# A change to a kernel

A Trainium2 kernel in raw Bass for eight cores. Each change is traced through the code before it is run; then its result is given, and at the end why.

## The kernel

This version passes the check below. Parts that the changes do not touch are left out, as marked.

~~~python
from contextlib import ExitStack
import concourse.bass as bass
from concourse import mybir
ALU = mybir.AluOpType
ACT = mybir.ActivationFunctionType
AX = mybir.AxisListType
F32 = mybir.dt.float32
F32R = mybir.dt.float32r
I32 = mybir.dt.int32
CORES = 8
P = 128
R = 512 // CORES
H = 1024
KT = H // P
KH = KT // 2
NF = 8
NPAIR = 6
NG = NF // 2
NE = NF + 2
D1, D2, DC = 512, 256, 16
BANK = 512
SQ = 32
HALVES = ((0, KH), (KH, KH))
QUARTERS = ((0, KH), (KT, KH), (KH, KH), (KT + KH, KH))
def by_rows(layer, parts):
# ... lines 26 to 41 stand in the diff
SEL_N1, SEL_N2, SEL_A1, SEL_O1, SEL_Z, SEL_T1, SEL_T2 = range(7)
N_SEL = 7
EXTRA_ROWS = 16
LO_AT = 32
EK = LO_AT + EXTRA_ROWS
X_BIAS, X_WD = 0, H
X_W = X_WD + D1
# ... lines 49 to 65 stand in the diff
        def place(name, shape, dt, at=None):
            size = 4
            for n in shape[1:]:
                size *= n
            if at is None:
                at = used[0]
                used[0] += (size + 31) // 32 * 32
            return nc.alloc_sbuf_tensor_at(name, shape, dt, offset=at)
# ... lines 74 to 78 left out
        w_raw = place("w_raw", [P, RAW_RING, UNIT], F32, at_ring)
        w_lo = place("w_lo", [P, RAW_RING, UNIT], F32R, at_ring)
        w_hi = place("w_hi", [P, HI_RING, UNIT], F32R)
# ... lines 82 to 86 left out
        e_rows = [place(f"e_rows{g}", [P, H], F32, at_rows[g]) for g in range(NG)]
        rest = e_rows[0]
        or1 = place("or1", [P, 2, KT, 2, R], F32R)
        entries = place("entries", [P, KT, NE, R], F32)
        rows_a = place("rows_a", [P, H], F32)
        rows_b = place("rows_b", [P, H], F32, at_rows[2])
        t_rows = place("t_rows", [P, H], F32)
        at_st = area(3 * KT * 2 * R * 4)
        and2 = place("and2", [P, KT, 2, R], F32R, at_st)
# ... lines 96 to 102 stand in the diff
        con = place("con", [P, C_COLS], F32)
        w3_sb = place("w3_sb", [R, D2], F32)
        y_terms = place("y_terms", [R, D2], F32)
        y = place("y", [R, SQ], F32)
# ... lines 107 to 138 stand in the diff
        tps = [ctx.enter_context(nc.psum_tensor(f"tps{i}", [P, KT, P], F32)) for i in range(2)]
        def halved(h):
            return slice(h * KH, (h + 1) * KH)
        sums = [[t[:, h * KH:h * KH + KH // 2, :].rearrange("p k (j b) -> p (k j) b", j=2) for h in range(2)] for t in tps]
        ident = con[:, C_IDENT:C_IDENT + P]
        half_sum = con[:, C_SUM:C_SUM + R]
        field_no = con[:, C_FIELD_NO:C_FIELD_NO + NF]
        pair_fields = ints_f[:, I_FIELD + 2:I_FIELD + NF]
        n0, n1 = ints_f[:, I_FIELD:I_FIELD + 1], ints_f[:, I_FIELD + 1:I_FIELD + 2]
        def sem(name):
            return ctx.enter_context(nc.semaphore(name))
        ints_in, consts_in, w3_in = sem("ints_in"), sem("consts_in"), sem("w3_in")
        extras_zero, extras_in = sem("extras_zero"), sem("extras_in")
        raw_in = [sem(f"raw_in{i}") for i in range(RAW_RING)]
        hi_set, lo_set, unit_used = sem("hi_set"), sem("lo_set"), sem("unit_used")
        extras_hi, extras_lo = sem("extras_hi"), sem("extras_lo")
# ... lines 155 to 170 stand in the diff
        block = ctx.enter_context(nc.Block())
        @block.sync
        def _(sp):
            sp.dma_start(ints_i[:], ints).then_inc(ints_in, 16)
# ... lines 175 to 187 stand in the diff
            sp.wait_ge(stored_second, 16)
        @block.gpsimd
        def _(pool):
# ... lines 191 to 197 stand in the diff
            def bank(a, b):
                return acc[a][:, b * BANK:(b + 1) * BANK]
            def part_of(x, part, k0):
                return lambda i: x[:, part, k0 + i, :]
# ... lines 202 to 218 stand in the diff
                for k in range(h * KH, (h + 1) * KH):
                    ins = pe.transpose(tp[:, k, :], rows[:, k * P:(k + 1) * P], ident)
                ins.then_inc(done, 1)
            def summed_transposes(dst, rows, done):
                for k in range(KH):
                    ins = pe.matmul(dst[:, k, :], rows[:, k * P:(k + 1) * P], half_sum, start=True, stop=True)
                ins.then_inc(done, 1)
            def busy(n):
                for _ in range(n):
# ... lines 228 to 242 stand in the diff
                              start=h == 0 and k == 0, stop=False)
                lo_pass(u, bank(0, b), part_of(x, HI, h * KH))
                if h == 1:
# ... lines 246 to 254 stand in the diff
            for i in range(4):
                u, h, b = U_N2 + i, i // 2, i % 2
                pe.wait_ge(hid_hi, h + 1)
                hi_pass(u, bank(1, b), part_of(hid, HI, h * KH))
                lo_pass(u, bank(1, b), part_of(hid, HI, h * KH))
                if i == 0:
# ... lines 261 to 270 stand in the diff
                u, q, b = U_A1 + i, i // 2, i % 2
                xs, k0 = and1[q % 2], q // 2 * KH
                pe.wait_ge(slot_hi, 2 * q + 2)
# ... lines 274 to 279 stand in the diff
                hi_pass(u, bank(0, b), part_of(xs, LO, k0), q == 3).then_inc(unit_used, 1)
            for b in range(2):
                bias(bank(1, b), BANK, b, SEL_O1)
            for i in range(8):
                u, q, b = U_O1 + i, i // 2, i % 2
                pe.wait_ge(slot_hi, 9 + q % 2)
                pe.wait_ge(slot_lo, 9 + q % 2)
                xs = both_of(or1[:, q % 2], q // 2 * KH)
                hi_pass(u, bank(1, b), xs)
                lo_pass(u, bank(1, b), xs, q == 3).then_inc(unit_used, 1)
# ... lines 290 to 294 left out
            for i in range(4):
# ... lines 296 to 298 left out
                xs = both_of(and2, h * KH)
                hi_pass(u, bank(0, b), xs)
                lo_pass(u, bank(0, b), xs).then_inc(unit_used, 1)
                if i in (1, 2):
# ... lines 303 to 354 stand in the diff
                act.activation(rows[:, cols], acc[a][:, cols], func).then_inc(ready, 1)
            def entry_hi(dst, entry, tiles, ready):
                act.copy(dst, entries[:, tiles, bass.ds(entry, 1), :]).then_inc(ready, 1)
# ... lines 358 to 386 stand in the diff
            weights_hi(6)
            act.wait_ge(hid_tp, 1)
            act.copy(hid[:, HI, halved(0), :], tps[0][:, halved(0), :]).then_inc(hid_hi, 1)
            read_out(rows_a, 0, 1, ACT.Relu, U_N1 + 4, n1_rows)
            weights_hi(7)
# ... lines 392 to 399 stand in the diff
            act.wait_ge(t_set[0], 1)
            for j in range(2):
                entry_hi(halves_of(and1[0])[:, halved(0), j:j + 1, :], slot[2 * j], halved(0), slot_hi)
            read_out(t_rows, 1, 1, ACT.Tanh, U_N2 + 4, n2_rows)
            for j in range(2):
                entry_hi(halves_of(and1[1])[:, halved(0), j:j + 1, :], slot[2 * j + 1], halved(0), slot_hi)
# ... lines 406 to 419 left out
            for h in range(2):
                act.wait_ge(and_tp, h + 1)
                act.copy(and2[:, halved(h), HI, :], sums[0][h]).then_inc(and_hi, 1)
                weights_hi(20 + h)
            for u in range(22, U_A2 + 2):
                weights_hi(u)
            for b in range(2):
                if b == 0:
# ... lines 428 to 452 stand in the diff
        def _(dve):
            links = [0]
            def link(ins):
                links[0] += 1
# ... lines 457 to 465 stand in the diff
            def halves_of(x, part):
# ... lines 467 to 541 stand in the diff
            dve.wait_ge(hid_hi, 1)
            dve.tensor_tensor(hid[:, LO, halved(0), :], tps[0][:, halved(0), :], hid[:, HI, halved(0), :].bitcast(F32),
                              ALU.subtract).then_inc(hid_lo, 1)
            weights_lo(7)
# ... lines 546 to 554 stand in the diff
                    entry_lo(halves_of(and1[g], LO)[:, halved(h), j:j + 1, :], halves_of(and1[g], HI)[:, halved(h), j:j + 1, :],
                             slot[2 * j + g], halved(h), slot_lo)
            and_lo_part(0, 0)
            and_lo_part(1, 0)
            dve.wait_ge(t_tp, 2)
            dve.tensor_copy(entries[:, halved(1), NF:NE, :].rearrange("p k j b -> p k (j b)"), tps[1][:, halved(1), :]).then_inc(t_set[1], 1)
# ... lines 561 to 572 left out
            for h in range(2):
                dve.wait_ge(and_hi, h + 1)
                dve.tensor_tensor(and2[:, halved(h), LO, :], sums[0][h], and2[:, halved(h), HI, :].bitcast(F32),
                                  ALU.subtract).then_inc(and_lo, 1)
                weights_lo(20 + h)
            weights_lo(22)
            add_rest(NG)
            for u in range(23, U_A2 + 4):
                weights_lo(u)
            for h in range(2):
                dve.wait_ge(or_hi, h + 1)
                dve.scalar_tensor_tensor(out=or2[:, halved(h), LO, :], in0=sums[1][h], scalar=0.0,
# ... lines 585 to 616 stand in the diff
            dve.transpose(y_row[:], y[:]).then_inc(y_set, 1)
def kernel(**inputs):
    import numpy as np
    import concourse.bacc as bacc
    from concourse.bass_utils import run_bass_kernel_spmd
    a = {n: np.asarray(v) for n, v in inputs.items()}
    tables = [a[f"tbl_{f}"] for f in range(NF)]
# ... lines 624 to 633 stand in the diff
    for kind, row, n in ((SEL_O1, B_O1, 1), (SEL_Z, B_A2, 2), (SEL_Z, B_O2, 1), (SEL_T1, B_T1, 1), (SEL_T2, B_T2, 1)):
        times[row, kind, 0] = n
    biases = np.zeros((EXTRA_ROWS, H), np.float32)
    for row, b in ((B_N1, rec["bn1"]), (B_N2, rec["bn2"]), (B_A1, rec["ba1"]), (B_O1, rec["bo1"]), (B_A2, rec["ba2"]),
# ... lines 638 to 648 stand in the diff
        rows = slice(c * R, (c + 1) * R)
# ... lines 650 to 661 stand in the diff
    results = run_bass_kernel_spmd(nc, in_maps, core_ids=list(range(CORES))).results
    return np.concatenate([r["out"] for r in results], axis=0)
~~~

## The check

Each version is built for the chip and then run in the instruction-level simulator with its race detector on. The run must end, and the outputs must be finite and agree with the reference within bounds. A version can fail by a data race, a semaphore race, a deadlock, NaN or inf, wrong values, a read of memory that it has not written, or a refusal by the build. The simulator fills memory that was never written with NaN and refuses most reads of bytes that still belong to an earlier tile.

## Change 1, to the kernel above

~~~diff
--- before.py
+++ after.py
@@ -26,16 +26,23 @@
     return [(layer, k, n, c, BANK) for k, n in parts for c in (0, BANK)]
 UNITS = (by_rows("n1", HALVES) + by_rows("n2", HALVES) + by_rows("a1", QUARTERS) + by_rows("o1", QUARTERS)
          + by_rows("a2", HALVES)
-         + [("o2", 0, KH, 0, BANK), ("o2", KH, KH, 0, BANK), ("o2", 0, KH, BANK, BANK), ("o2", 4, 2, BANK, BANK),
-            ("o2", 6, 2, BANK, BANK)]
-         + [("t1", 0, KH, 0, D1), ("t1", 4, 2, 0, D1), ("t1", 6, 1, 0, D1), ("t1", 7, 1, 0, D1)]
-         + [("t2", 0, D1 // P, 0, D2)])
+         + [("o2", 0, KH, 0, BANK), ("o2", 4, 2, 0, BANK), ("o2", 6, 2, 0, BANK)]
+         + [("o2", k, n, BANK, BANK) for k, n in ((0, 2), (2, 2), (4, 2), (6, 1), (7, 1))]
+         + [("t1", k, n, 0, D1) for k, n in ((0, 2), (2, 2), (4, 2), (6, 1), (7, 1))])
 N_UNIT = len(UNITS)
-FIRST = {name: [v[0] for v in UNITS].index(name) for name in ("n1", "n2", "a1", "o1", "a2", "o2", "t1", "t2")}
-U_N1, U_N2, U_A1, U_O1, U_A2, U_O2, U_T1, U_T2 = FIRST.values()
+FIRST = {name: [v[0] for v in UNITS].index(name) for name in ("n1", "n2", "a1", "o1", "a2", "o2", "t1")}
+U_N1, U_N2, U_A1, U_O1, U_A2, U_O2, U_T1 = FIRST.values()
+U_Z1 = U_O2 + 3
+DIRECT = (U_Z1 + 3, U_Z1 + 4, U_T1 + 4)
+SPLIT = [u for u in range(N_UNIT) if u not in DIRECT]
+IN_TURN = list(range(U_Z1 + 2)) + [U_Z1 + 3, U_Z1 + 4, U_Z1 + 2, U_T1, U_T1 + 1, U_T1 + 4, U_T1 + 2, U_T1 + 3]
+USED = {u: n + 1 for n, u in enumerate(IN_TURN)}
 UNIT = KH * BANK
 RAW_RING = 9
 HI_RING = 4
+T2_AT = 20
+def split_no(u):
+    return SPLIT.index(u)
 def unit_columns(u):
     return UNITS[u][2] * UNITS[u][4]
 B_N1, B_N2, B_A1, B_O1, B_A2, B_O2, B_T1, B_T2 = range(8)
@@ -49,17 +56,17 @@
 X_DENSE = X_W
 X_TIMES = X_DENSE + R
 X_COLS = X_TIMES + 2 * N_SEL
-I_IDS = 0
-I_OFFS = I_IDS + NG
-I_FIELD = I_OFFS + NG
+I_IDS, I_FIELD = 0, NF
 I_MINE = I_FIELD + NF
 I_COLS = I_MINE + 1
 C_IDENT, C_SUM = 0, P
 C_FIELD_NO = C_SUM + R
-C_SECOND = C_FIELD_NO + NF
+C_OFFS = C_FIELD_NO + NF
+C_PLACE = C_OFFS + NF
+C_SECOND = C_PLACE + NG
 C_COLS = C_SECOND + 1
 WARM_UP, BUSY_SHORT, BUSY_LONG = 36, 4, 6
-def program(nc, table, ints, consts, extras, w3, stream, out):
+def program(nc, table, ints, consts, extras, w3, stream, wt2, out):
     V = table.shape[0]
     with ExitStack() as ctx:
         used = [(nc.sbuf_base + 63) // 64 * 64]
@@ -96,7 +103,10 @@
         or2 = place("or2", [P, KT, 2, R], F32R, at_st + KT * 2 * R * 4)
         z = place("z", [P, KT, 2, R], F32R, at_st + 2 * KT * 2 * R * 4)
         extras_raw = place("extras_raw", [EK, X_COLS], F32, at_st)
-        h1 = place("h1", [P, D1 // P * 2 + 1, R], F32R)
+        or2_last = place("or2_last", [P, 2, R], F32)
+        z_last = place("z_last", [P, R], F32)
+        h1 = place("h1", [P, D1 // P, R], F32)
+        t2 = place("t2", [P, D1 // P, D2], F32)
         ex = place("ex", [EK, X_W], F32R)
         sel = place("sel", [EK, N_SEL, P], F32R)
         dense = place("dense", [EK, 2, R], F32R)
@@ -107,32 +117,43 @@
         y_row = place("y_row", [R, SQ], F32)
         ints_i = place("ints_i", [P, I_COLS], I32)
         ints_f = place("ints_f", [P, I_COLS], F32)
+        row_no = place("row_no", [P, NF], F32)
+        same = place("same", [P, 1], F32)
+        wrap = place("wrap", [P, 1], F32)
+        step = place("step", [P, 1], F32)
+        second = place("second", [P, 1], F32)
+        mine = place("mine", [P, 1], F32)
+        mine_pick = place("mine_pick", [P, NF], F32)
+        mine_row = place("mine_row", [P, 1], F32)
+        mine_idx = place("mine_idx", [P, 1], I32)
+        is_second = place("is_second", [P, NF], F32)
+        field_le0 = place("field_le0", [P, NF], F32)
+        field_le1 = place("field_le1", [P, NF], F32)
+        is_n0 = place("is_n0", [P, NF], F32)
+        is_n1 = place("is_n1", [P, NF], F32)
+        first_two = place("first_two", [P, NF], F32)
+        in_not = place("in_not", [P, NF], F32)
+        order = place("order", [P, NF], F32)
+        placed = place("placed", [P, NF], F32)
+        entry_of = place("entry_of", [P, NF], F32)
+        gathered = place("gathered", [P, NG, NF], F32)
+        picked = place("picked", [P, NG, NF], F32)
+        e_row = place("e_row", [P, NG], F32)
         e_idx = place("e_idx", [P, NG], I32)
-        slot_n0 = place("slot_n0", [P, NPAIR], F32)
-        slot_n1 = place("slot_n1", [P, NPAIR], F32)
-        slot_in = place("slot_in", [P, NPAIR], F32)
-        slot_up = place("slot_up", [P, NPAIR], F32)
-        slot_add = place("slot_add", [P, NPAIR], F32)
+        slot_is = place("slot_is", [P, NPAIR, NF], F32)
+        slot_pick = place("slot_pick", [P, NPAIR, NF], F32)
         slot_no = place("slot_no", [P, NPAIR], F32)
         slot_entry = place("slot_entry", [P, NPAIR], I32)
-        slot_is = place("slot_is", [P, NPAIR, NF], F32)
-        is_n0 = place("is_n0", [P, NF], F32)
-        is_n1 = place("is_n1", [P, NF], F32)
-        in_not = place("in_not", [P, NF], F32)
         paired = place("paired", [P, NF], F32)
-        unpaired = place("unpaired", [P, NF], F32)
         n_paired = place("n_paired", [P, 1], F32)
         count = place("count", [P, 1], F32)
         inv_count = place("inv_count", [P, 1], F32)
         used_up = place("used_up", [P, NF], F32)
         alone = place("alone", [P, NF], F32)
+        alone_pick = place("alone_pick", [P, NG, NF], F32)
         w_rest = place("w_rest", [P, NG], F32)
-        is_mine = place("is_mine", [P, NF], F32)
+        t_alone = place("t_alone", [P, NF], F32)
         t_pick = place("t_pick", [P, NF], F32)
-        t_sum = place("t_sum", [P, 1], F32)
-        same = place("same", [P, 1], F32)
-        again = place("again", [P, 1], F32)
-        t_once = place("t_once", [P, 1], F32)
         w_t = place("w_t", [P, 1], F32)
         nc.sbuf_tensor("fence", [P, used[0] - nc.sbuf_base], mybir.dt.uint8).__enter__()
         acc = [ctx.enter_context(nc.psum_tensor(f"acc{i}", [P, H], F32)) for i in range(2)]
@@ -155,16 +176,18 @@
         prep, idx_set, entry_set = sem("prep"), sem("idx_set"), sem("entry_set")
         rows_in = [sem(f"rows_in{g}") for g in range(NG)]
         rest_added = sem("rest_added")
+        t2_in = sem("t2_in")
+        x_tp, x_hi, x_lo, x_kept = sem("x_tp"), sem("x_hi"), sem("x_lo"), sem("x_kept")
         emb_tp, emb_set = sem("emb_tp"), [sem("emb_set0"), sem("emb_set1")]
-        x_hi, x_lo = sem("x_hi"), sem("x_lo")
         n1_rows, hid_tp, hid_hi, hid_lo = sem("n1_rows"), sem("hid_tp"), sem("hid_hi"), sem("hid_lo")
         n2_rows, t_tp, t_set = sem("n2_rows"), sem("t_tp"), [sem("t_set0"), sem("t_set1")]
         slot_hi, slot_lo = sem("slot_hi"), sem("slot_lo")
         a1_rows, and_tp, and_hi, and_lo = sem("a1_rows"), sem("and_tp"), sem("and_hi"), sem("and_lo")
         o1_rows, or_tp, or_hi, or_lo = sem("o1_rows"), sem("or_tp"), sem("or_hi"), sem("or_lo")
+        or_last, z_end = sem("or_last"), sem("z_end")
         z_rows, z_tp, z_hi, z_lo = sem("z_rows"), sem("z_tp"), sem("z_hi"), sem("z_lo")
         t1_rows = sem("t1_rows")
-        h1_tp, h1_hi, h1_lo, h1_pad = sem("h1_tp"), sem("h1_hi"), sem("h1_lo"), sem("h1_pad")
+        h1_tp, h1_set, t2_done = sem("h1_tp"), sem("h1_set"), sem("t2_done")
         y_zero, y_summed, y_set = sem("y_zero"), sem("y_summed"), sem("y_set")
         stored, stored_second = sem("stored"), sem("stored_second")
         HI, LO = 0, 1
@@ -175,13 +198,18 @@
             at = 0
             for u in range(N_UNIT):
                 n = unit_columns(u)
-                if u in (1, 2):
-                    sp.wait_ge(rows_in[u], 16)
                 if u >= RAW_RING:
-                    sp.wait_ge(unit_used, u - RAW_RING + 1)
+                    sp.wait_ge(unit_used, USED[u - RAW_RING])
                 sp.dma_start(w_raw[:, u % RAW_RING, 0:n],
                              stream[at:at + P * n].rearrange("(p c) -> p c", p=P)).then_inc(raw_in[u % RAW_RING], 16)
                 at += P * n
+                if u == 0:
+                    sp.wait_ge(extras_zero, 1)
+                    for row in (0, LO_AT):
+                        sp.dma_start(extras_raw[row:row + EXTRA_ROWS, :], extras).then_inc(extras_in, 16)
+                if u == T2_AT:
+                    sp.dma_start(t2[:], wt2.rearrange("(k p) n -> p k n", p=P)).then_inc(t2_in, 16)
+                    sp.dma_start(w3_sb[:], w3).then_inc(w3_in, 16)
             sp.wait_ge(y_set, 1)
             sp.dma_start(out[0:SQ, :].rearrange("b o -> o b"), y_row[0:1, :]).then_inc(stored, 16)
             sp.wait_ge(stored, 16)
@@ -191,7 +219,12 @@
             pool.memset(extras_raw[0:LO_AT, :], 0.0).then_inc(extras_zero, 1)
             pool.wait_ge(idx_set, 1)
             for g in range(NG):
-                pool.indirect_dma_start(e_rows[g][:], None, table, bass.IndirectOffsetOnAxis(ap=e_idx[:, g:g + 1], axis=0),
+                if g == 1:
+                    pool.wait_ge(idx_set, 2)
+                if g > 0:
+                    pool.wait_ge(raw_in[g], 16)
+                idx = e_idx[:, g:g + 1] if g > 0 else mine_idx[:]
+                pool.indirect_dma_start(e_rows[g][:], None, table, bass.IndirectOffsetOnAxis(ap=idx, axis=0),
                                         bounds_check=V - 1, oob_is_err=False).then_inc(rows_in[g], 16)
         @block.tensor
         def _(pe):
@@ -202,17 +235,20 @@
             def both_of(x, k0):
                 return lambda i: x[:, k0 + i].rearrange("p j b -> p (j b)")
             def hi_pass(u, dst, x_of, stop=False):
-                pe.wait_ge(hi_set, u + 1)
+                pe.wait_ge(hi_set, split_no(u) + 1)
                 _, _, tiles, _, n = UNITS[u]
                 for i in range(tiles):
-                    ins = pe.matmul(dst, x_of(i), w_hi[:, u % HI_RING, i * n:(i + 1) * n], start=False, stop=stop and i == tiles - 1)
+                    ins = pe.matmul(dst, x_of(i), w_hi[:, split_no(u) % HI_RING, i * n:(i + 1) * n], start=False, stop=stop and i == tiles - 1)
                 return ins
             def lo_pass(u, dst, x_of, stop=False):
-                pe.wait_ge(lo_set, u + 1)
+                pe.wait_ge(lo_set, split_no(u) + 1)
                 _, _, tiles, _, n = UNITS[u]
                 for i in range(tiles):
                     ins = pe.matmul(dst, x_of(i), w_lo[:, u % RAW_RING, i * n:(i + 1) * n], start=False, stop=stop and i == tiles - 1)
                 return ins
+            def direct(u, dst, x, stop=False):
+                pe.wait_ge(raw_in[u % RAW_RING], 16 * (u // RAW_RING + 1))
+                return pe.matmul(dst[0:R, :], x, w_raw[:, u % RAW_RING, 0:UNITS[u][4]], start=False, stop=stop)
             def bias(dst, n, b, kind, start=True):
                 pe.matmul(dst, sel[:, kind, :], ex[:, X_BIAS + b * BANK:X_BIAS + b * BANK + n], start=start, stop=False)
             def transposes(tp, rows, h, done):
@@ -228,15 +264,18 @@
                     pe.transpose(tps[1][:, KT - 1, :], ident, ident)
             pe.wait_ge(consts_in, 16)
             busy(WARM_UP)
-            for g in range(NG):
+            def embedded(g):
                 pe.wait_ge(rows_in[g], 16)
                 for h in range(2):
-                    if g >= 2:
+                    if g > 1:
                         pe.wait_ge(emb_set[h], g - 1)
-                    transposes(tps[g % 2], e_rows[g], h, emb_tp)
+                    transposes(tps[1], e_rows[g], h, emb_tp)
+            pe.wait_ge(rows_in[0], 16)
+            for h in range(2):
+                transposes(tps[0], e_rows[0], h, x_tp)
             for i in range(4):
                 u, h, b = U_N1 + i, i // 2, i % 2
-                pe.wait_ge(x_hi, 2 * h + 2)
+                pe.wait_ge(x_hi, h + 1)
                 pe.wait_ge(hi_set, u + 1)
                 for k in range(KH):
                     pe.matmul(bank(0, b), x[:, HI, h * KH + k, :], w_hi[:, u % HI_RING, k * BANK:(k + 1) * BANK],
@@ -246,9 +285,10 @@
                     pe.wait_ge(extras_lo, 1)
                     bias(bank(0, b), BANK, b, SEL_N1, start=False)
                 if i == 3:
+                    pe.wait_ge(x_kept, 2)
                     pe.wait_ge(n1_rows, 1)
                     transposes(tps[0], rows_a, 0, hid_tp)
-                pe.wait_ge(x_lo, 2 * h + 2)
+                pe.wait_ge(x_lo, h + 1)
                 hi_pass(u, bank(0, b), part_of(x, LO, h * KH), h == 1).then_inc(unit_used, 1)
             for b in range(2):
                 bias(bank(1, b), BANK, b, SEL_N2)
@@ -261,10 +301,13 @@
                     pe.wait_ge(n1_rows, 2)
                     transposes(tps[0], rows_a, 1, hid_tp)
                 if i == 3:
+                    pe.wait_ge(emb_set[0], NG - 1)
                     pe.wait_ge(n2_rows, 1)
                     transposes(tps[1], t_rows, 0, t_tp)
                 pe.wait_ge(hid_lo, h + 1)
                 hi_pass(u, bank(1, b), part_of(hid, LO, h * KH), h == 1).then_inc(unit_used, 1)
+                if i < NG - 1:
+                    embedded(i + 1)
             for b in range(2):
                 bias(bank(0, b), BANK, b, SEL_A1)
             for i in range(8):
@@ -274,6 +317,7 @@
                 hi_pass(u, bank(0, b), part_of(xs, HI, k0))
                 lo_pass(u, bank(0, b), part_of(xs, HI, k0))
                 if i == 0:
+                    pe.wait_ge(emb_set[1], NG - 1)
                     pe.wait_ge(n2_rows, 2)
                     transposes(tps[1], t_rows, 1, t_tp)
                 pe.wait_ge(slot_lo, 2 * q + 2)
@@ -303,52 +347,58 @@
                     pe.wait_ge(o1_rows, i)
                     summed_transposes(sums[1][i - 1], rows_b[:, (i - 1) * BANK:i * BANK], or_tp)
             bias(bank(1, 0), D1, 0, SEL_T1)
-            for u in range(U_O2, U_T1):
-                _, k0, _, c0, _ = UNITS[u]
-                b = c0 // BANK
+            pe.matmul(bank(1, 0), dense[:].rearrange("p j b -> p (j b)"), ex[:, X_WD:X_WD + D1], start=False, stop=False)
+            def two_passes(u, dst, xs, stop=False):
+                hi_pass(u, dst, xs)
+                return lo_pass(u, dst, xs, stop)
+            for u in range(U_O2, U_Z1):
+                k0 = UNITS[u][1]
                 pe.wait_ge(or_hi, k0 // KH + 1)
                 pe.wait_ge(or_lo, k0 // KH + 1)
-                xs = both_of(or2, k0)
-                last = u in (U_O2 + 1, U_T1 - 1)
-                hi_pass(u, bank(0, b), xs)
-                lo_pass(u, bank(0, b), xs, last).then_inc(unit_used, 1)
-                if u == U_O2 + 2:
-                    pe.wait_ge(z_rows, 1)
-                    summed_transposes(sums[0][0], rows_a[:, 0:BANK], z_tp)
-            pe.matmul(bank(1, 0), dense[:].rearrange("p j b -> p (j b)"), ex[:, X_WD:X_WD + D1], start=False, stop=False)
-            for u in range(U_T1, U_T2):
-                _, k0, _, _, _ = UNITS[u]
-                if u == U_T1 + 1:
-                    pe.wait_ge(z_rows, 2)
-                    summed_transposes(sums[0][1], rows_a[:, BANK:H], z_tp)
-                pe.wait_ge(z_hi, k0 // KH + 1)
-                pe.wait_ge(z_lo, k0 // KH + 1)
-                xs = both_of(z, k0)
-                hi_pass(u, bank(1, 0), xs)
-                lo_pass(u, bank(1, 0), xs, u == U_T2 - 1).then_inc(unit_used, 1)
+                two_passes(u, bank(0, 0), both_of(or2, k0), u == U_Z1 - 1).then_inc(unit_used, 1)
+            two_passes(U_Z1, bank(0, 1), both_of(or2, 0)).then_inc(unit_used, 1)
+            pe.wait_ge(z_rows, 1)
+            summed_transposes(sums[0][0], rows_a[:, 0:BANK], z_tp)
+            two_passes(U_Z1 + 1, bank(0, 1), both_of(or2, 2)).then_inc(unit_used, 1)
+            pe.wait_ge(or_last, 1)
+            direct(U_Z1 + 3, bank(0, 1), or2_last[:, 0, :]).then_inc(unit_used, 1)
+            direct(U_Z1 + 4, bank(0, 1), or2_last[:, 1, :]).then_inc(unit_used, 1)
+            two_passes(U_Z1 + 2, bank(0, 1), both_of(or2, 4), True).then_inc(unit_used, 1)
+            pe.wait_ge(z_rows, 2)
+            summed_transposes(sums[0][1], rows_a[:, BANK:H], z_tp)
+            for u in (U_T1, U_T1 + 1):
+                pe.wait_ge(z_hi, 1)
+                pe.wait_ge(z_lo, 1)
+                two_passes(u, bank(1, 0), both_of(z, UNITS[u][1])).then_inc(unit_used, 1)
+            pe.wait_ge(z_end, 1)
+            direct(U_T1 + 4, bank(1, 0), z_last[:]).then_inc(unit_used, 1)
+            for u in (U_T1 + 2, U_T1 + 3):
+                pe.wait_ge(z_hi, 2)
+                pe.wait_ge(z_lo, 2)
+                two_passes(u, bank(1, 0), both_of(z, UNITS[u][1]), u == U_T1 + 3).then_inc(unit_used, 1)
             top2 = acc[1][:, BANK:BANK + D2]
             bias(top2, D2, 0, SEL_T2)
             busy(BUSY_SHORT)
-            pe.wait_ge(t1_rows, 1)
-            summed_transposes(sums[1][0], rows_b[:, 0:D1], h1_tp)
+            for b in range(2):
+                pe.wait_ge(t1_rows, b + 1)
+                for k in range(2 * b, 2 * b + 2):
+                    ins = pe.matmul(sums[1][0][:, k, :], rows_b[:, k * P:(k + 1) * P], half_sum, start=True, stop=True)
+            ins.then_inc(h1_tp, 1)
             busy(BUSY_LONG)
-            pe.wait_ge(h1_pad, 1)
-            pe.wait_ge(h1_hi, 1)
-            pe.wait_ge(h1_lo, 1)
-            def h1_of(part):
-                return lambda k: h1[:, 2 * k + part:2 * k + part + 2, :].rearrange("p j b -> p (j b)")
-            hi_pass(U_T2, top2, h1_of(HI))
-            hi_pass(U_T2, top2, h1_of(LO))
-            lo_pass(U_T2, top2, h1_of(HI), True).then_inc(unit_used, 1)
+            pe.wait_ge(t2_in, 16)
+            pe.wait_ge(h1_set, 1)
+            for k in range(D1 // P):
+                ins = pe.matmul(top2[0:R, :], h1[:, k, :], t2[:, k, :], start=False, stop=k == D1 // P - 1)
+            ins.then_inc(t2_done, 1)
         @block.scalar
         def _(act):
             act.dma_start(con[:], consts).then_inc(consts_in, 16)
             def weights_hi(u):
                 act.wait_ge(raw_in[u % RAW_RING], 16 * (u // RAW_RING + 1))
-                if u >= HI_RING:
-                    act.wait_ge(unit_used, u - HI_RING + 1)
+                if split_no(u) >= HI_RING:
+                    act.wait_ge(unit_used, USED[SPLIT[split_no(u) - HI_RING]])
                 n = unit_columns(u)
-                act.copy(w_hi[:, u % HI_RING, 0:n], w_raw[:, u % RAW_RING, 0:n]).then_inc(hi_set, 1)
+                act.copy(w_hi[:, split_no(u) % HI_RING, 0:n], w_raw[:, u % RAW_RING, 0:n]).then_inc(hi_set, 1)
             def read_out(rows, a, b, func, after, ready):
                 cols = slice(b * BANK, (b + 1) * BANK)
                 act.wait_ge(unit_used, after)
@@ -358,29 +408,24 @@
             def halves_of(x):
                 return x[:, HI].rearrange("p k (j b) -> p k j b", j=2)
             weights_hi(0)
-            act.dma_start(extras_raw[LO_AT:EK, :], extras).then_inc(extras_in, 16)
-            act.wait_ge(extras_zero, 1)
-            act.dma_start(extras_raw[0:EXTRA_ROWS, :], extras).then_inc(extras_in, 16)
-            act.dma_start(w3_sb[:], w3.partition_broadcast(R)).then_inc(w3_in, 16)
-            act.wait_ge(ints_in, 16)
-            field = [act.value_load(ints_i[0:1, I_FIELD + j:I_FIELD + j + 1], min_val=0, max_val=NF - 1) for j in range(2)]
-            act.wait_ge(entry_set, 1)
-            slot = [act.value_load(slot_entry[0:1, s:s + 1], min_val=0, max_val=NE - 1) for s in range(NPAIR)]
-            for g in range(NG):
-                act.wait_ge(emb_tp, 2 * g + 1)
-                act.copy(entries[:, halved(0), 2 * g:2 * g + 2, :].rearrange("p k j b -> p k (j b)"),
-                         tps[g % 2][:, halved(0), :]).then_inc(emb_set[0], 1)
-            for h in range(2):
-                act.wait_ge(emb_set[h], NG)
-                for j in range(2):
-                    entry_hi(halves_of(x)[:, halved(h), j:j + 1, :], field[j], halved(h), x_hi)
-                weights_hi(1 + h)
-            weights_hi(3)
             act.wait_ge(extras_in, 32)
             act.copy(ex[:], extras_raw[:, 0:X_W])
             act.copy(sel[:].rearrange("p s (j b) -> p (s j) b", j=2),
                      extras_raw[:, X_TIMES:X_COLS].unsqueeze(2).broadcast_to([EK, 2 * N_SEL, R]))
             act.copy(dense[:, HI, :], extras_raw[:, X_DENSE:X_DENSE + R]).then_inc(extras_hi, 1)
+            act.wait_ge(entry_set, 1)
+            slot = [act.value_load(slot_entry[0:1, s:s + 1], min_val=0, max_val=NE - 1) for s in range(NPAIR)]
+            weights_hi(1)
+            for h in range(2):
+                act.wait_ge(x_tp, h + 1)
+                act.copy(x[:, HI, halved(h), :], tps[0][:, halved(h), :]).then_inc(x_hi, 1)
+            weights_hi(2)
+            weights_hi(3)
+            act.copy(entries[:, halved(0), 0:2, :].rearrange("p k j b -> p k (j b)"), tps[0][:, halved(0), :]).then_inc(x_kept, 1)
+            def embedded(g):
+                act.wait_ge(emb_tp, 2 * g - 1)
+                act.copy(entries[:, halved(0), 2 * g:2 * g + 2, :].rearrange("p k j b -> p k (j b)"),
+                         tps[1][:, halved(0), :]).then_inc(emb_set[0], 1)
             weights_hi(4)
             weights_hi(5)
             read_out(rows_a, 0, 0, ACT.Relu, U_N1 + 3, n1_rows)
@@ -392,8 +437,11 @@
             act.wait_ge(hid_tp, 2)
             act.copy(hid[:, HI, halved(1), :], tps[0][:, halved(1), :]).then_inc(hid_hi, 1)
             weights_hi(8)
+            embedded(1)
             weights_hi(9)
+            embedded(2)
             read_out(t_rows, 1, 0, ACT.Tanh, U_N2 + 3, n2_rows)
+            embedded(3)
             weights_hi(10)
             act.wait_ge(t_tp, 1)
             act.copy(entries[:, halved(0), NF:NE, :].rearrange("p k j b -> p k (j b)"), tps[1][:, halved(0), :]).then_inc(t_set[0], 1)
@@ -428,25 +476,29 @@
                     act.wait_ge(rest_added, NG)
                 read_out(rows_b, 1, b, ACT.Copy, U_O1 + 7 + b, o1_rows)
                 weights_hi(U_A2 + 2 + b)
-            for h in range(2):
-                act.wait_ge(or_tp, h + 1)
-                act.activation(or2[:, halved(h), HI, :], sums[1][h], ACT.Relu).then_inc(or_hi, 1)
-                weights_hi(U_O2 + h)
-            for u in range(U_O2 + 2, U_T1 + 1):
+            act.wait_ge(or_tp, 1)
+            act.activation(or2[:, halved(0), HI, :], sums[1][0], ACT.Relu).then_inc(or_hi, 1)
+            weights_hi(U_O2)
+            act.wait_ge(or_tp, 2)
+            act.activation(or2[:, halved(1), HI, :], sums[1][1], ACT.Relu).then_inc(or_hi, 1)
+            weights_hi(U_O2 + 1)
+            act.activation(or2_last[:], sums[1][1][:, 2:KH, :], ACT.Relu).then_inc(or_last, 1)
+            for u in range(U_O2 + 2, U_Z1 + 3):
                 weights_hi(u)
             act.wait_ge(z_tp, 1)
             act.copy(z[:, halved(0), HI, :], sums[0][0]).then_inc(z_hi, 1)
-            weights_hi(U_T1 + 1)
+            weights_hi(U_T1)
             act.wait_ge(z_tp, 2)
             act.copy(z[:, halved(1), HI, :], sums[0][1]).then_inc(z_hi, 1)
-            weights_hi(U_T1 + 2)
-            weights_hi(U_T1 + 3)
-            act.wait_ge(unit_used, U_T2)
-            act.copy(rows_b[:, 0:D1], acc[1][:, 0:D1]).then_inc(t1_rows, 1)
-            weights_hi(U_T2)
+            act.copy(z_last[:], sums[0][1][:, KH - 1, :]).then_inc(z_end, 1)
+            for u in range(U_T1 + 1, U_T1 + 4):
+                weights_hi(u)
+            act.wait_ge(unit_used, N_UNIT)
+            for b in range(2):
+                cols = slice(b * D1 // 2, (b + 1) * D1 // 2)
+                act.copy(rows_b[:, cols], acc[1][:, cols]).then_inc(t1_rows, 1)
             act.wait_ge(h1_tp, 1)
-            act.activation(h1[:, 0:2 * D1 // P, :].rearrange("p (k j) b -> p k j b", j=2)[:, :, HI, :], sums[1][0],
-                           ACT.Relu).then_inc(h1_hi, 1)
+            act.activation(h1[:], sums[1][0], ACT.Relu).then_inc(h1_set, 1)
             act.wait_ge(y_set, 1)
             act.dma_start(out[SQ:R, :].rearrange("b o -> o b"), y_row[SQ:SQ + 1, :]).then_inc(stored_second, 16)
         @block.vector
@@ -457,9 +509,9 @@
                 ins.then_inc(prep, 1)
                 dve.wait_ge(prep, links[0])
             def weights_lo(u):
-                dve.wait_ge(hi_set, u + 1)
+                dve.wait_ge(hi_set, split_no(u) + 1)
                 n = unit_columns(u)
-                dve.tensor_tensor(w_lo[:, u % RAW_RING, 0:n], w_raw[:, u % RAW_RING, 0:n], w_hi[:, u % HI_RING, 0:n].bitcast(F32),
+                dve.tensor_tensor(w_lo[:, u % RAW_RING, 0:n], w_raw[:, u % RAW_RING, 0:n], w_hi[:, split_no(u) % HI_RING, 0:n].bitcast(F32),
                                   ALU.subtract).then_inc(lo_set, 1)
             def entry_lo(dst, hi, entry, tiles, ready):
                 dve.tensor_tensor(dst, entries[:, tiles, bass.ds(entry, 1), :], hi.bitcast(F32), ALU.subtract).then_inc(ready, 1)
@@ -467,75 +519,86 @@
                 return x[:, part].rearrange("p k (j b) -> p k j b", j=2)
             def add_rest(n):
                 if n == 0:
-                    dve.wait_ge(emb_tp, 2)
+                    dve.wait_ge(x_tp, 2)
                     ins = dve.tensor_scalar(rest[:], rest[:], w_rest[:, 0:1], None, ALU.mult)
                 else:
                     dve.wait_ge(rest_added, n)
                     if n < NG:
                         dve.wait_ge(rows_in[n], 16)
-                        dve.wait_ge(emb_tp, 2 * n + 2)
+                        dve.wait_ge(emb_tp, 2 * n)
                     else:
                         dve.wait_ge(n2_rows, 2)
                     rows, w = (e_rows[n], w_rest[:, n:n + 1]) if n < NG else (t_rows, w_t)
                     ins = dve.scalar_tensor_tensor(out=rest[:], in0=rows[:], scalar=w[:, 0:1], in1=rest[:],
                                                    op0=ALU.mult, op1=ALU.add)
                 ins.then_inc(rest_added, 1)
-            dve.memset(h1[:, 2 * D1 // P, :].bitcast(F32), 0.0).then_inc(h1_pad, 1)
             dve.memset(y[:], 0.0).then_inc(y_zero, 1)
             dve.wait_ge(ints_in, 16)
-            dve.tensor_tensor(e_idx[:], ints_i[:, I_IDS:I_IDS + NG], ints_i[:, I_OFFS:I_OFFS + NG], ALU.add).then_inc(idx_set, 1)
             link(dve.tensor_copy(ints_f[:], ints_i[:]))
-            dve.tensor_scalar(slot_n0[:], pair_fields, n0, None, ALU.is_equal)
-            dve.tensor_scalar(slot_up[:], pair_fields, -1.0, float(NE - 1), ALU.mult, ALU.add)
-            link(dve.tensor_scalar(slot_n1[:], pair_fields, n1, None, ALU.is_equal))
-            link(dve.tensor_tensor(slot_in[:], slot_n0[:], slot_n1[:], ALU.max))
-            link(dve.tensor_tensor(slot_add[:], slot_in[:], slot_up[:], ALU.mult))
-            link(dve.tensor_tensor(slot_add[:], slot_add[:], slot_n0[:], ALU.subtract))
-            link(dve.tensor_tensor(slot_no[:], slot_add[:], pair_fields, ALU.add))
-            dve.tensor_copy(slot_entry[:], slot_no[:]).then_inc(entry_set, 1)
+            dve.tensor_tensor(same[:], n0, n1, ALU.is_equal)
+            link(dve.tensor_scalar(wrap[:], n1, float(NF - 1), float(-NF), ALU.is_ge, ALU.mult))
+            link(dve.scalar_tensor_tensor(out=step[:], in0=wrap[:], scalar=1.0, in1=same[:], op0=ALU.add, op1=ALU.mult))
             dve.wait_ge(consts_in, 16)
+            dve.tensor_tensor(row_no[:], ints_f[:, I_IDS:I_IDS + NF], con[:, C_OFFS:C_OFFS + NF], ALU.add)
+            dve.tensor_tensor(second[:], n1, step[:], ALU.add)
+            link(dve.scalar_tensor_tensor(out=mine[:], in0=step[:], scalar=con[:, C_SECOND:C_SECOND + 1],
+                                          in1=ints_f[:, I_MINE:I_MINE + 1], op0=ALU.mult, op1=ALU.add))
+            link(dve.scalar_tensor_tensor(out=mine_pick[:], in0=field_no, scalar=mine[:, 0:1], in1=row_no[:],
+                                          op0=ALU.is_equal, op1=ALU.mult))
+            link(dve.tensor_reduce(mine_row[:], mine_pick[:], AX.X, ALU.add))
+            dve.tensor_copy(mine_idx[:], mine_row[:]).then_inc(idx_set, 1)
             dve.tensor_scalar(is_n0[:], field_no, n0, None, ALU.is_equal)
             dve.tensor_scalar(is_n1[:], field_no, n1, None, ALU.is_equal)
-            dve.tensor_tensor(same[:], n0, n1, ALU.is_equal)
-            dve.tensor_scalar(is_mine[:], field_no, ints_f[:, I_MINE:I_MINE + 1], None, ALU.is_equal)
+            dve.tensor_scalar(is_second[:], field_no, second[:, 0:1], None, ALU.is_equal)
+            dve.tensor_scalar(field_le1[:], field_no, second[:, 0:1], None, ALU.is_le)
+            link(dve.scalar_tensor_tensor(out=field_le0[:], in0=field_no, scalar=n0, in1=field_no, op0=ALU.is_le, op1=ALU.add))
+            dve.tensor_tensor(in_not[:], is_n0[:], is_n1[:], ALU.max)
+            dve.tensor_tensor(first_two[:], is_n0[:], is_second[:], ALU.add)
+            link(dve.tensor_tensor(order[:], field_le0[:], field_le1[:], ALU.add))
+            link(dve.scalar_tensor_tensor(out=placed[:], in0=first_two[:], scalar=0.0, in1=order[:], op0=ALU.is_equal, op1=ALU.mult))
+            link(dve.tensor_tensor(placed[:], placed[:], is_second[:], ALU.add))
+            link(dve.tensor_tensor(gathered[:], con[:, C_PLACE:C_PLACE + NG].unsqueeze(2).broadcast_to([P, NG, NF]),
+                                   placed[:].unsqueeze(1).broadcast_to([P, NG, NF]), ALU.is_equal))
+            link(dve.tensor_tensor(picked[:], gathered[:], row_no[:].unsqueeze(1).broadcast_to([P, NG, NF]), ALU.mult))
+            link(dve.tensor_reduce(e_row[:], picked[:], AX.X, ALU.add))
+            dve.tensor_copy(e_idx[:], e_row[:]).then_inc(idx_set, 1)
+            dve.scalar_tensor_tensor(out=entry_of[:], in0=in_not[:], scalar=float(NF), in1=placed[:], op0=ALU.mult, op1=ALU.add)
             link(dve.tensor_tensor(slot_is[:], pair_fields.unsqueeze(2).broadcast_to([P, NPAIR, NF]),
                                    field_no.unsqueeze(1).broadcast_to([P, NPAIR, NF]), ALU.is_equal))
-            dve.tensor_tensor(in_not[:], is_n0[:], is_n1[:], ALU.max)
-            dve.scalar_tensor_tensor(out=again[:], in0=same[:], scalar=-1.0, in1=con[:, C_SECOND:C_SECOND + 1], op0=ALU.mult, op1=ALU.mult)
+            link(dve.tensor_tensor(slot_pick[:], slot_is[:], entry_of[:].unsqueeze(1).broadcast_to([P, NPAIR, NF]), ALU.mult))
+            link(dve.tensor_reduce(slot_no[:], slot_pick[:], AX.X, ALU.add))
+            dve.tensor_copy(slot_entry[:], slot_no[:]).then_inc(entry_set, 1)
             link(dve.tensor_reduce(paired[:], slot_is[:].rearrange("p s f -> p f s"), AX.X, ALU.max))
-            dve.tensor_scalar(unpaired[:], paired[:], -1.0, 1.0, ALU.mult, ALU.add)
             dve.tensor_tensor(used_up[:], paired[:], in_not[:], ALU.max)
+            dve.tensor_tensor(t_alone[:], in_not[:], paired[:], ALU.is_gt)
             link(dve.tensor_reduce(n_paired[:], paired[:], AX.X, ALU.add))
-            dve.tensor_tensor(t_pick[:], is_mine[:], unpaired[:], ALU.mult)
             link(dve.tensor_scalar(count[:], n_paired[:], -1.0, float(NF + NPAIR // 2), ALU.mult, ALU.add))
-            dve.tensor_reduce(t_sum[:], t_pick[:], AX.X, ALU.add)
             link(dve.reciprocal(inv_count[:], count[:]))
-            dve.scalar_tensor_tensor(out=t_once[:], in0=again[:], scalar=1.0, in1=inv_count[:], op0=ALU.add, op1=ALU.mult)
-            link(dve.tensor_scalar(alone[:], used_up[:], 0.0, inv_count[:, 0:1], ALU.is_equal, ALU.mult))
-            by_pair = alone[:].rearrange("p (g j) -> p g j", j=2)
-            dve.tensor_tensor(w_t[:], t_sum[:], t_once[:], ALU.mult)
-            dve.tensor_copy(w_rest[0:R, :], by_pair[0:R, :, 0])
-            link(dve.tensor_copy(w_rest[R:P, :], by_pair[R:P, :, 1]))
-            field = [dve.value_load(ints_i[0:1, I_FIELD + j:I_FIELD + j + 1], min_val=0, max_val=NF - 1) for j in range(2)]
+            dve.tensor_scalar(alone[:], used_up[:], 0.0, inv_count[:, 0:1], ALU.is_equal, ALU.mult)
+            link(dve.scalar_tensor_tensor(out=t_pick[:], in0=t_alone[:], scalar=inv_count[:, 0:1], in1=gathered[:, 0, :],
+                                          op0=ALU.mult, op1=ALU.mult))
+            link(dve.tensor_tensor(alone_pick[:], gathered[:], alone[:].unsqueeze(1).broadcast_to([P, NG, NF]), ALU.mult))
+            dve.tensor_reduce(w_t[:], t_pick[:], AX.X, ALU.add)
+            link(dve.tensor_reduce(w_rest[:], alone_pick[:], AX.X, ALU.add))
             dve.wait_ge(entry_set, 1)
             slot = [dve.value_load(slot_entry[0:1, s:s + 1], min_val=0, max_val=NE - 1) for s in range(NPAIR)]
             weights_lo(0)
-            for g in range(NG):
-                dve.wait_ge(emb_tp, 2 * g + 2)
-                dve.tensor_copy(entries[:, halved(1), 2 * g:2 * g + 2, :].rearrange("p k j b -> p k (j b)"),
-                                tps[g % 2][:, halved(1), :]).then_inc(emb_set[1], 1)
-            for h in range(2):
-                dve.wait_ge(emb_set[h], NG)
-                for j in range(2):
-                    dve.wait_ge(x_hi, 2 * h + j + 1)
-                    entry_lo(halves_of(x, LO)[:, halved(h), j:j + 1, :], halves_of(x, HI)[:, halved(h), j:j + 1, :],
-                             field[j], halved(h), x_lo)
-                weights_lo(1 + h)
-            weights_lo(3)
             dve.wait_ge(extras_hi, 1)
             dve.tensor_tensor(dense[:, LO, :], extras_raw[:, X_DENSE:X_DENSE + R], dense[:, HI, :].bitcast(F32), ALU.subtract)
             dve.tensor_tensor(ex[LO_AT:EK, :], extras_raw[LO_AT:EK, 0:X_W], ex[LO_AT:EK, :].bitcast(F32),
                               ALU.subtract).then_inc(extras_lo, 1)
+            for h in range(2):
+                dve.wait_ge(x_hi, h + 1)
+                dve.tensor_tensor(x[:, LO, halved(h), :], tps[0][:, halved(h), :], x[:, HI, halved(h), :].bitcast(F32),
+                                  ALU.subtract).then_inc(x_lo, 1)
+            weights_lo(1)
+            weights_lo(2)
+            weights_lo(3)
+            dve.tensor_copy(entries[:, halved(1), 0:2, :].rearrange("p k j b -> p k (j b)"), tps[0][:, halved(1), :]).then_inc(x_kept, 1)
+            def embedded(g):
+                dve.wait_ge(emb_tp, 2 * g)
+                dve.tensor_copy(entries[:, halved(1), 2 * g:2 * g + 2, :].rearrange("p k j b -> p k (j b)"),
+                                tps[1][:, halved(1), :]).then_inc(emb_set[1], 1)
             weights_lo(4)
             weights_lo(5)
             weights_lo(6)
@@ -546,9 +609,9 @@
             dve.wait_ge(hid_hi, 2)
             dve.tensor_tensor(hid[:, LO, halved(1), :], tps[0][:, halved(1), :], hid[:, HI, halved(1), :].bitcast(F32),
                               ALU.subtract).then_inc(hid_lo, 1)
-            weights_lo(8)
-            weights_lo(9)
-            weights_lo(10)
+            for u in range(8, 11):
+                weights_lo(u)
+                embedded(u - 7)
             def and_lo_part(g, h):
                 for j in range(2):
                     dve.wait_ge(slot_hi, 4 * h + 2 * g + j + 1)
@@ -585,32 +648,28 @@
                                          in1=or2[:, halved(h), HI, :].bitcast(F32), op0=ALU.max, op1=ALU.subtract).then_inc(or_lo, 1)
                 weights_lo(U_O2 + h)
             weights_lo(U_O2 + 2)
+            weights_lo(U_Z1)
             def z_read_out(b, after):
                 cols = slice(b * BANK, (b + 1) * BANK)
                 dve.wait_ge(unit_used, after)
                 dve.scalar_tensor_tensor(out=rows_a[:, cols], in0=acc[0][:, cols], scalar=inv_count[:, 0:1], in1=rest[:, cols],
                                          op0=ALU.mult, op1=ALU.add).then_inc(z_rows, 1)
+            def z_lo_part(h):
+                dve.wait_ge(z_hi, h + 1)
+                dve.tensor_tensor(z[:, halved(h), LO, :], sums[0][h], z[:, halved(h), HI, :].bitcast(F32), ALU.subtract).then_inc(z_lo, 1)
             dve.wait_ge(rest_added, NG + 1)
-            z_read_out(0, U_O2 + 2)
-            weights_lo(U_O2 + 3)
-            weights_lo(U_O2 + 4)
+            z_read_out(0, USED[U_Z1 - 1])
+            weights_lo(U_Z1 + 1)
+            weights_lo(U_Z1 + 2)
+            z_lo_part(0)
+            z_read_out(1, USED[U_Z1 + 2])
             weights_lo(U_T1)
-            dve.wait_ge(z_hi, 1)
-            dve.tensor_tensor(z[:, halved(0), LO, :], sums[0][0], z[:, halved(0), HI, :].bitcast(F32), ALU.subtract).then_inc(z_lo, 1)
-            z_read_out(1, U_T1)
-            weights_lo(U_T1 + 1)
-            dve.wait_ge(z_hi, 2)
-            dve.tensor_tensor(z[:, halved(1), LO, :], sums[0][1], z[:, halved(1), HI, :].bitcast(F32), ALU.subtract).then_inc(z_lo, 1)
-            weights_lo(U_T1 + 2)
-            weights_lo(U_T1 + 3)
-            weights_lo(U_T2)
-            dve.wait_ge(h1_hi, 1)
-            h1_parts = h1[:, 0:2 * D1 // P, :].rearrange("p (k j) b -> p k j b", j=2)
-            dve.scalar_tensor_tensor(out=h1_parts[:, :, LO, :], in0=sums[1][0], scalar=0.0,
-                                     in1=h1_parts[:, :, HI, :].bitcast(F32), op0=ALU.max, op1=ALU.subtract).then_inc(h1_lo, 1)
+            z_lo_part(1)
+            for u in range(U_T1 + 1, U_T1 + 4):
+                weights_lo(u)
             dve.wait_ge(y_zero, 1)
             dve.wait_ge(w3_in, 16)
-            dve.wait_ge(unit_used, N_UNIT)
+            dve.wait_ge(t2_done, 1)
             dve.scalar_tensor_tensor(out=y_terms[:], in0=acc[1][0:R, BANK:BANK + D2], scalar=0.0, in1=w3_sb[:],
                                      op0=ALU.max, op1=ALU.mult, accum_out=y[:, 0:1]).then_inc(y_summed, 1)
             dve.wait_ge(y_summed, 1)
@@ -624,10 +683,9 @@
     offsets = np.cumsum([0] + [t.shape[0] for t in tables[:-1]])
     rec = {n: a["L0_rec_" + n] for n in ("Wn1", "bn1", "Wn2", "bn2", "Wa1", "ba1", "Wa2", "ba2", "Wo1", "bo1", "Wo2", "bo2")}
     fields = np.concatenate([a["L0_rec_not_idx"], a["L0_rec_and_pairs"].reshape(-1), a["L0_rec_or_pairs"].reshape(-1)])
-    def by_place(v):
-        return np.concatenate([v[:, 0::2], v[:, 1::2]], axis=0)
-    second = np.repeat(np.arange(2), R)[:, None]
-    consts = np.concatenate([np.eye(P), np.tile(np.eye(R), (2, 1)), np.tile(np.arange(NF), (P, 1)), second], axis=1).astype(np.float32)
+    places = np.repeat(np.arange(NF).reshape(NG, 2).T, R, axis=0)
+    consts = np.concatenate([np.eye(P), np.tile(np.eye(R), (2, 1)), np.tile(np.arange(NF), (P, 1)),
+                             np.tile(offsets, (P, 1)), places, places[:, :1]], axis=1).astype(np.float32)
     times = np.zeros((EXTRA_ROWS, N_SEL, 2), np.float32)
     for kind, row in ((SEL_N1, B_N1), (SEL_N2, B_N2), (SEL_A1, B_A1)):
         times[row, kind, :] = 1
@@ -638,11 +696,11 @@
                    (B_O2, rec["bo2"]), (B_T1, a["b_top1"]), (B_T2, a["b_top2"])):
         biases[row, :b.shape[0]] = b
     weights = {"n1": rec["Wn1"], "n2": rec["Wn2"], "a1": rec["Wa1"], "o1": rec["Wo1"], "a2": rec["Wa2"], "o2": rec["Wo2"],
-               "t1": a["W_top1"][:H], "t2": a["W_top2"]}
+               "t1": a["W_top1"][:H]}
     parts = [weights[name][k * P:(k + n) * P, c:c + m].reshape(n, P, m).transpose(1, 0, 2).reshape(-1) for name, k, n, c, m in UNITS]
     shared = {
-        "table": np.concatenate(tables), "consts": consts, "w3": np.ascontiguousarray(a["W_top3"].reshape(-1)),
-        "stream": np.concatenate(parts),
+        "table": np.concatenate(tables), "consts": consts, "w3": np.tile(a["W_top3"].reshape(1, -1), (R, 1)),
+        "stream": np.concatenate(parts), "wt2": a["W_top2"],
     }
     in_maps = []
     for c in range(CORES):
@@ -650,12 +708,11 @@
         ids = a["ids"][rows]
         in_maps.append({
             **shared,
-            "ints": np.concatenate([by_place(ids), by_place(np.tile(offsets, (R, 1))), np.tile(fields, (P, 1)),
-                                    np.repeat(fields[:2], R)[:, None]], axis=1).astype(ids.dtype),
+            "ints": np.concatenate([np.tile(ids, (2, 1)), np.tile(fields, (P, 1)), np.repeat(fields[:2], R)[:, None]], axis=1),
             "extras": np.concatenate([biases, a["W_top1"][H:], a["dense_ctx"][rows].T, times.reshape(EXTRA_ROWS, -1)], axis=1),
         })
     nc = bacc.Bacc("TRN2", target_bir_lowering=False, num_devices=1)
-    order = ("table", "ints", "consts", "extras", "w3", "stream")
+    order = ("table", "ints", "consts", "extras", "w3", "stream", "wt2")
     args = [nc.dram_tensor(n, in_maps[0][n].shape, mybir.dt.from_np(in_maps[0][n].dtype), kind="ExternalInput").ap() for n in order]
     out = nc.dram_tensor("out", (R, 1), F32, kind="ExternalOutput").ap()
     program(nc, *args, out)
~~~

### Trace

1. Hunks in order.
 - Unit list: o2 becomes 3 + 5 units, t1 five units, t2 leaves the stream. DIRECT, SPLIT, IN_TURN, USED and split_no are new.
 - Columns of `ints` and `con` change.
 - New SBUF names: or2_last, z_last, h1 as F32, t2, and the index scratch.
 - Semaphores: x_tp, x_kept, t2_in, or_last, z_end, h1_set, t2_done are new.
 - SP: ring waits through USED, plus the extras, t2 and w3 DMAs.
 - Pool: a first gather by mine_idx, the others after idx_set 2 and raw_in[g].
 - PE: x comes from tps[0], groups 1..3 go through tps[1] during N2, and there are direct fp32 matmuls.
 - ACT and DVE: matching reorder and new index arithmetic.
 - Host: consts, ints, w3, wt2.

2. Unit numbers. n1 0-3, n2 4-7, a1 8-15, o1 16-23, a2 24-27, U_O2=28, U_Z1=31, U_T1=36, N_UNIT=41. DIRECT=(34,35,40). USED is u+1 up to 32, then 34→34, 35→35, 33→36, 36→37, 37→38, 40→39, 38→40, 39→41. PE increments in the order 31, 32, 34, 35, 33, 36, 37, 40, 38, 39, which matches IN_TURN.

3. Raw ring. SP for u=9 waits USED[0]=1; u=20 waits 12; u=40 waits USED[31]=32. Slot u%9 is freed only by unit u-9, so each wait covers the right reader. Direct unit 34 is in slot 7 after 7, 16, 25 and waits 16*(3+1)=64; unit 40 is in slot 4 and waits 80. No unit past 40 refills those slots, and no weights_lo writes over 34, 35 or 40 although w_lo shares at_ring.

4. Hi ring. Unit 36 has split 34, slot 2, and waits USED[30]=31. Unit 37: slot 3, USED[31]=32. Unit 38: slot 0, USED[32]=33. Unit 39: slot 1, USED[33]=36. ACT calls weights_hi in split order, so hi_set equals split_no+1, and DVE's lo_set follows the same order.

5. Index arithmetic, n0=2, n1=5. same=0, step=0, second=5. For f=0, order = 0+1+1 = 2; f=1 gives 3; f=3 gives 4; f=4 gives 5; f=6 gives 6; f=7 gives 7; n0 is 0 and second is 1. That is a permutation of 0..7. With n0=n1=7, wrap=-8, step=-7, second=0: distinct from n0. With n0=n1=3, second=4. `places` is 0,2,4,6 for the lower half and 1,3,5,7 for the upper, so group g holds places 2g and 2g+1.

6. Does the upper half compute the wrong NOT when the fields are equal? It processes `second`, but entry_of adds NF only where in_not is 1, so n0 gives entry 8 and entry 9 is never chosen. t_alone is 0 at `second`, so w_t is 0 there. The old formula also gave 8 for equal fields and 9 for a distinct n1. Weights w_rest pick alone[f] by gathered, including group 0.

7. Same-engine dependencies on DVE. `same` is unlinked, but the following link on wrap comes later in the strict FIFO before step. row_no and second precede the link on mine. is_n0, is_n1, is_second and field_le1 precede the link on field_le0. entry_of precedes the link on slot_is. alone precedes the link on t_pick, and w_t the link on w_rest. The passing code links only the last of such groups too; here each consumer stands after that link's wait. The new con columns are read after `dve.wait_ge(consts_in, 16)`.

8. Pool. mine_idx is signalled as idx_set 1 and e_idx as 2, both by DVE in order. raw_in[1..3] ≥16 can be met only by units 1..3, because units 10..12 start after unit_used, hence after the first landed. `ints` loses `.astype`; the int64 offsets that could have widened it are gone, so ids and fields need only share a dtype. The drawn dtypes are not printed.

9. Start order. SP issues unit 0, waits extras_zero, and sends both copies of extras. Rows 0..31 are zeroed and rows 32..47 are written by DMA, so all 48 rows are set at extras_in 32. ACT then waits entry_set, which needs only ints and consts, with con's DMA issued first on ACT. No cycle.

10. N1. PE writes tps[0], ACT copies half h at x_tp h+1, DVE subtracts at x_hi h+1. The hid transposes overwrite tps[0] only after x_kept 2, from both engines, behind their weights 3. ACT's first N2 weights need unit_used 1 and 2. Closed.

11. N2. PE embedded(1), (2), (3) follow i=0,1,2. emb_tp reaches 2,4,6; ACT waits 1,3,5 and DVE 2,4,6. For g=2 PE waits emb_set 1, given by ACT after weights_hi(8) (unit_used 5) and DVE after weights_lo(8). For g=3 it waits 2: ACT's weights_hi(9) needs unit_used 6, incremented before PE's embedded(2). ACT's read_out at 7 precedes its embedded(3), and PE increments 7 before its own. The t transposes wait emb_set 3. No cycle and no overwritten half.

12. Tail. PE 28, 29, 30 use bank(0,0); DVE reads it at 31 while PE works in bank(0,1). After unit 31 PE waits z_rows 1, which needs only lo 31. Unit 32 needs hi 33 and lo 33; ACT reaches hi 33 before z_tp, and DVE reaches lo 33 before z_lo_part(0). z_read_out(1) waits 36, after units 34, 35, 33. Unit 36 gets lo 35 after that read-out, and unit 37 gets hi 36 after z_tp 2. PE 40 waits z_end. ACT then waits 41, met by unit 39.

13. Direct operands. or2_last holds tiles 6 and 7, matching k=6 and 7; z_last is tile 7. `dst[0:R, :]` adds to the high rows, and half_sum adds both halves later. These fp32 matmuls use start=False after the bank's bias. The last layer multiplies h1 [128,64] by t2 [128,256] four times into top2[0:R], after t2_in; w3_sb is filled by tiled rows. SEL_T2 puts the bias in the first half only.

14. PSUM reads by two engines. `act.copy(z_last[:], sums[0][1][:, KH - 1, :])` follows z_hi 2 at once, while DVE's z_lo_part(1) reads that same bank after z_hi 2. or2_last against or_lo part 1 and ACT's x_kept copy against x_lo part 0 have the same form. Nothing orders these pairs. On the chip, two engines reading one bank × quadrant together collide, per the Trainium skill's page "PSUM — Partial Sum Buffer". All are reads, so no bytes depend on order in the memory-race sense; whether the detector counts reads against reads is not settled by the printed lines. This remains open.

15. PSUM writes against reads. busy(BUSY_SHORT) writes tps[1] bank 1 after or_last and or_lo were waited for. BUSY_LONG runs beside ACT reading bank 0. No write overlaps a read.

16. Space. t2 adds 4096 bytes, or2_last and z_last 768, small scratch about 1 KiB; h1 shrinks by 1280. Several offsets lie in lines left out, so the total cannot be formed.

17. Weighing. Waits, ring counts and arithmetic close. The riskiest new access is z_last beside z_lo_part(1); as a memory race it is closed by both being reads behind `act.wait_ge(z_tp, 2)`, with a collision check as the remaining danger. The forecast is a pass, with a bank conflict as the leading alternative.

Verdict before the run: it passes the check (chance of passing: 69 in 100).

### Result

The version failed with a data race.

~~~text
PsumBankConflict: PSUM bank conflict (core 0): Activation READ(tps0) and the earlier DVE READ(tps0) both use PSUM bank 4, partitions 0-31, and nothing orders them: the earlier instruction is DVE instruction #45 and engine Activation is only synchronized with DVE instructions through #30.
Prior Instruction I-1324 : DVE TensorTensor wait:S[x_hi]>=1 out=[dt.float32r@x_52_set+1024:[[2048, 128], [1, 512]]] in=[dt.float32@tps0_set:[[1024, 128], [1, 512]], dt.float32@x_52_set:[[2048, 128], [1, 512]]] op=AluOpType.subtract  update:S[x_lo]++1
Current Instruction I-970 : ACT TensorCopy out=[dt.float32@entries_61_set:[[5120, 128], [640, 4], [1, 128]]] in=[dt.float32@tps0_set:[[1024, 128], [1, 512]]]  update:S[x_kept]++1
~~~

## Trying a fix

Step 14 already found this. The message pairs ACT's `x_kept` copy of tps0 (bank 4) with DVE instruction #45, the half-0 `x_lo` subtraction; ACT knows DVE only through #30. ACT must wait for DVE's read; `or2_last` and `z_last` need the same on `or_lo` and `z_lo`.

~~~diff
--- before.py
+++ after.py
@@ -422,4 +422,5 @@
             weights_hi(2)
             weights_hi(3)
+            act.wait_ge(x_lo, 1)
             act.copy(entries[:, halved(0), 0:2, :].rearrange("p k j b -> p k (j b)"), tps[0][:, halved(0), :]).then_inc(x_kept, 1)
             def embedded(g):
@@ -483,4 +484,5 @@
             act.activation(or2[:, halved(1), HI, :], sums[1][1], ACT.Relu).then_inc(or_hi, 1)
             weights_hi(U_O2 + 1)
+            act.wait_ge(or_lo, 2)
             act.activation(or2_last[:], sums[1][1][:, 2:KH, :], ACT.Relu).then_inc(or_last, 1)
             for u in range(U_O2 + 2, U_Z1 + 3):
@@ -491,4 +493,5 @@
             act.wait_ge(z_tp, 2)
             act.copy(z[:, halved(1), HI, :], sums[0][1]).then_inc(z_hi, 1)
+            act.wait_ge(z_lo, 2)
             act.copy(z_last[:], sums[0][1][:, KH - 1, :]).then_inc(z_end, 1)
             for u in range(U_T1 + 1, U_T1 + 4):
~~~

Each of ACT's second reads now follows DVE's read of that bank. The new risk is a cycle, but DVE reaches `x_lo` 1, `or_lo` 2 and `z_lo` 2 with only weights ACT has already split: units 0, 28 and 36 are the last ones needed. The left-out lines and later faults that the first stop hid, in the tail or in the values, remain possible. A pass is likely. Chance of passing: 85 in 100.

The patched version passed the check.

The run confirms that the three waits let the kernel pass; it tested none of them alone, and the patched version was not run on a chip. The patch cures the fault by real order. It gives up some overlap: `z_end` now follows `z_lo` 2, so ACT's `z_last` copy can no longer run beside the second low part of z. Units 34 and 35 had no lead over `or_lo` 2 either, because PE already waits for `or_lo` 2 before unit 29. A DVE wait on `z_end` before `z_lo_part(1)`, in place of ACT's wait on `z_lo`, would order the z pair the other way; it was not run.

## Why change 1 failed

The rule is that of the PSUM page in the Trainium skill: two engines may not use one bank and quadrant at once, reads against reads included. Before the change ACT copied `halved(0)` and DVE `halved(1)` of each group, in different banks, and the split of x read `entries` in SBUF. A chip is exposed: overlapping ACT and DVE reads raise `PSUM_COLLISION` and mostly return wrong data. Whether these reads overlap is a matter of timing.

The trace in hindsight. Step 14 found the reported pair and the two like it, then argued "All are reads, so no bytes depend on order in the memory-race sense" and left the verdict open. Step 17 closed it as a memory race and kept a collision check only as a remaining danger. Being reads does not close a bank conflict: the check counts it as a data race, and the page cited in step 14 includes reads against reads. `act.wait_ge(z_tp, 2)` orders ACT after PE's transposes, not against DVE's `z_lo_part(1)`.

Step 10 ended "Closed" after checking PE's writes against the two readers and the weights' waits. It never compared ACT's `x_kept` copy with DVE's first subtraction.

The ring and hi-slot numbers of steps 3 and 4 recount correctly.

To carry over. When a change adds a read of a PSUM bank and quadrant that another engine also reads, look for an order between the two readers, not only after the writer. Reads of one bank and quadrant by two engines need an order just as a write and a read do, whichever engine goes first.
